# A change to a kernel

A Trainium2 kernel in Tile. Each change is traced through the code before it is run; then its result is given, and at the end why.

## The inputs

From the reference program:

~~~python
kernel_name = 'mk_adj_ffn_d2_adj_256_08e486'
~~~

The reference program's inputs, by name, type and shape:

~~~text
x: float32 [4096, 256]
adj: int32 [4096, 4096]
L0_gnn_W: float32 [4, 256, 64]
L0_gnn_a1: float32 [4, 64]
L0_gnn_a2: float32 [4, 64]
L0_ffn_ln_w: float32 [256]
L0_ffn_ln_b: float32 [256]
L0_ffn_W: float32 [256, 256]
L0_ffn_b: float32 [256]
L1_gnn_t: float32 []
L1_gnn_W1: float32 [4, 256, 64]
L1_gnn_a1: float32 [4, 128]
L1_gnn_W2: float32 [4, 256, 64]
L1_gnn_a2: float32 [4, 128]
L1_ffn_router_w1: float32 [256, 128]
L1_ffn_router_b1: float32 [128]
L1_ffn_router_w2: float32 [128, 6]
L1_ffn_router_b2: float32 [6]
L1_ffn_expert_w1: float32 [6, 256, 256]
L1_ffn_expert_b1: float32 [6, 256]
L1_ffn_expert_w2: float32 [6, 256, 256]
L1_ffn_expert_b2: float32 [6, 256]
L1_ffn_expert_w3: float32 [6, 256, 256]
L1_ffn_expert_b3: float32 [6, 256]
~~~

## The kernel

This version passes the check below. Lines that stand in the diff are not repeated here, as marked.

~~~python
# ... lines 1 to 3 stand in the diff
from concourse import mybir
from concourse.masks import make_identity
# ... lines 6 to 11 stand in the diff
PSUM = bass.MemoryType.PSUM
DRAM = bass.MemoryType.DRAM
P = 128
C = 256
KC = C // P
H = 4
D = C // H
E = 6
# ... lines 20 to 27 stand in the diff
def gnn_ffn_kernel(ctx: ExitStack, tc: tile.TileContext, a: dict, out: bass.AP):
    nc = tc.nc
    x, adj = a["x"], a["adj"]
    N = x.shape[0]
# ... lines 32 to 53 stand in the diff
        st = pool.tile([P, G, 6], F32, name="ln_st")
        mv = pool.tile([P, G, 2], F32, name="ln_mv")
        for r in range(G):
            nc.vector.bn_stats(st[:, r, :], src[:, r, :])
            nc.vector.bn_aggr(mv[:, r, :], st[:, r, :])
        rstd = pool.tile([P, G], F32, name="ln_rstd")
        nc.gpsimd.tensor_scalar(rstd, mv[:, :, 1], EPS, None, op0=OP.add)
        nc.gpsimd.tensor_tensor(rstd, rstd, mhalf, OP.pow)
        nmr = pool.tile([P, G], F32, name="ln_nmr")
        nc.vector.scalar_tensor_tensor(nmr, mv[:, :, 0], -1.0, rstd, op0=OP.mult, op1=OP.mult)
        for r in range(G):
            nc.gpsimd.tensor_scalar(
                dst[:, r, :], src[:, r, :], rstd[:, r : r + 1], nmr[:, r : r + 1], op0=OP.mult, op1=OP.add
            )
    def transposed(psum, src, name="tp"):
        ps = psum.tile([P, KC, GR], F32, name=name)
        for k in range(KC):
# ... lines 71 to 209 stand in the diff
        bias = one.tile([P, C], F32, name="bias")
        with tc.tile_pool(name="f_prep", bufs=1) as prep, tc.tile_pool(name="f_pps", bufs=1, space=PSUM) as pps:
            ln = prep.tile([2 * KC, P], F32, name="ln")
            nc.sync.dma_start(ln[:KC], a["L0_ffn_ln_w"].rearrange("(k p) -> k p", p=P))
            nc.sync.dma_start(ln[KC:], a["L0_ffn_ln_b"].rearrange("(k p) -> k p", p=P))
            wr = prep.tile([P, KC, C], F32, name="wr")
            nc.sync.dma_start(wr, a["L0_ffn_W"].rearrange("(k p) c -> p k c", p=P))
            nc.scalar.dma_start(bias, bcast_rows(a["L0_ffn_b"]))
            ps = pps.tile([P, 2 * KC], F32, name="ps_ln")
            nc.tensor.transpose(ps, ln, ident[: 2 * KC, : 2 * KC])
            lnT = prep.tile([P, 2 * KC], F32, name="lnT")
            nc.vector.tensor_copy(lnT, ps)
            lbb = prep.tile([P, KC, P], F32, name="lbb")
            nc.vector.tensor_copy(lbb, lnT[:, KC:, None].to_broadcast([P, KC, P]))
            ps = pps.tile([P, KC, C], F32, name="ps_w")
            for k in range(KC):
                for o in range(KC):
                    nc.tensor.transpose(ps[:, k, o * P : (o + 1) * P], wr[:, o, k * P : (k + 1) * P], ident)
            raw = prep.tile([P, KC, C], F32, name="raw")
            nc.vector.tensor_copy(raw, ps)
            ps = pps.tile([P, C], F32, name="ps_b")
            for k in range(KC):
                nc.vector.tensor_scalar(wT[:, k, :], raw[:, k, :], lnT[:, k : k + 1], None, op0=OP.mult)
                nc.tensor.matmul(ps, lbb[:, k, :], raw[:, k, :], start=(k == 0), stop=(k == KC - 1))
            nc.vector.tensor_tensor(bias, ps, bias, OP.add)
        work = scope.enter_context(tc.tile_pool(name="f_work", bufs=6))
        small = scope.enter_context(tc.tile_pool(name="f_small", bufs=8))
        ps_t = scope.enter_context(tc.tile_pool(name="f_pst", bufs=2, space=PSUM))
# ... lines 238 to 244 stand in the diff
                th = work.tile([P, G, C], F32, name="th")
                nc.scalar.activation(th, yg, AF.Tanh)
                nc.vector.scalar_tensor_tensor(th, th, 0.01, yg, op0=OP.mult, op1=OP.add)
                z = work.tile([P, G, C], F32, name="z")
                nc.scalar.activation(z, th, AF.Silu)
                n = work.tile([P, G, C], F32, name="n")
                normalise(small, n, z)
                pt = transposed(ps_t, n)
                nT = work.tile([P, KC, GR], F32, name="nT")
                nc.scalar.copy(nT, pt)
                po = ps_o.tile([P, G, C], F32, name="po")
                for r in range(G):
                    for k in range(KC):
                        nc.tensor.matmul(
                            po[:, r, :],
                            nT[:, k, r * P : (r + 1) * P],
                            wT[:, k, :],
                            start=(k == 0),
                            stop=(k == KC - 1),
                        )
# ... lines 265 to 279 stand in the diff
        rw1 = one.tile([P, KC, RH], F32, name="rw1")
        nc.sync.dma_start(rw1, a["L1_ffn_router_w1"].rearrange("(k p) f -> p k f", p=P))
        rw2 = one.tile([RH, E], F32, name="rw2")
        nc.sync.dma_start(rw2, a["L1_ffn_router_w2"])
        rb2 = one.tile([P, E], F32, name="rb2")
        nc.sync.dma_start(rb2, bcast_rows(a["L1_ffn_router_b2"]))
        ew = []
        for i in range(3):
            t = one.tile([P, E, KC, C], F32, name=f"ew{i}")
            src = a[f"L1_ffn_expert_w{i + 1}"]
            for e in range(E):
                nc.scalar.dma_start(t[:, e], src[e].rearrange("(k p) f -> p k f", p=P))
            ew.append(t)
        b3 = one.tile([E, C], F32, name="b3")
        nc.sync.dma_start(b3, a["L1_ffn_expert_b3"])
        NB = 1 + 2 * E * KC
        br = one.tile([NB, P], F32, name="br")
        nc.sync.dma_start(br[:1], a["L1_ffn_router_b1"][None, :])
        for i in range(2):
            at = 1 + i * E * KC
            nc.sync.dma_start(
                br[at : at + E * KC], a[f"L1_ffn_expert_b{i + 1}"].rearrange("e (k p) -> (e k) p", p=P)
            )
        bT = one.tile([P, NB], F32, name="bT")
        fT = one.tile([P, KC, N], F32, name="fT")
        wts = one.tile([P, NT, E], F32, name="wts")
        wtsT = one.tile([E, N], F32, name="wtsT")
        with tc.tile_pool(name="r_work", bufs=3) as work, tc.tile_pool(name="r_one", bufs=1) as rone, tc.tile_pool(
            name="r_ps", bufs=2, space=PSUM
        ) as psum:
            ps = psum.tile([P, GR], F32, name="ps_r")
            nc.tensor.transpose(ps[:, :NB], br, ident[:NB, :NB])
# ... lines 312 to 319 stand in the diff
                    nc.tensor.matmul(
                        ps[:RH], rw1[:, k, :], fT[:, k, g * GR : (g + 1) * GR], start=(k == 0), stop=(k == KC - 1)
                    )
                rh = work.tile([RH, GR], F32, name="rh")
                nc.scalar.activation(rh, ps[:RH], AF.Relu, bias=bT[:RH, 0:1])
                ps = psum.tile([P, G, E], F32, name="ps_l")
                for r in range(G):
                    nc.tensor.matmul(ps[:, r, :], rh[:, r * P : (r + 1) * P], rw2, start=True, stop=True)
                nc.vector.tensor_tensor(
                    lg[:, g * G : (g + 1) * G, :], ps, rb2[:, None, :].to_broadcast([P, G, E]), OP.add
                )
            def over(t):
                return t[:, :, None].to_broadcast([P, NT, E])
            def best(src, name):
                t = rone.tile([P, NT], F32, name=name)
                nc.vector.tensor_reduce(t, src, axis=AX.X, op=OP.max)
                return t
            nc.vector.tensor_tensor(lg, lg, over(best(lg, "lmax")), OP.subtract)
            nc.scalar.activation(lg, lg, AF.Exp)
            tot = rone.tile([P, NT], F32, name="tot")
            nc.vector.tensor_reduce(tot, lg, axis=AX.X, op=OP.add)
            nc.vector.reciprocal(tot, tot)
            nc.vector.tensor_tensor(lg, lg, over(tot), OP.mult)
            order = rone.tile([P, NT, E], F32, name="order")
            for e in range(E):
                nc.gpsimd.memset(order[:, :, e : e + 1], float(E - e))
            hot, tops = [], []
            for i in range(2):
                tops.append(best(lg, f"top{i}"))
                oh = rone.tile([P, NT, E], F32, name=f"hot{i}")
                nc.vector.tensor_tensor(oh, lg, over(tops[i]), OP.is_equal)
                nc.vector.tensor_tensor(oh, oh, order, OP.mult)
                nc.vector.tensor_tensor(oh, oh, over(best(oh, f"at{i}")), OP.is_equal)
                hot.append(oh)
                if i == 0:
                    nc.vector.scalar_tensor_tensor(lg, oh, -4.0, lg, op0=OP.mult, op1=OP.add)
            w2 = rone.tile([P, NT], F32, name="w2")
            nc.vector.tensor_tensor(w2, tops[1], tops[0], OP.subtract)
            nc.scalar.activation(w2, w2, AF.Exp)
            w1 = rone.tile([P, NT], F32, name="w1")
            nc.vector.tensor_scalar(w1, w2, 1.0, None, op0=OP.add)
            nc.vector.reciprocal(w1, w1)
            nc.vector.tensor_tensor(w2, w2, w1, OP.mult)
            nc.vector.tensor_tensor(wts, hot[0], over(w1), OP.mult)
            nc.vector.tensor_tensor(hot[1], hot[1], over(w2), OP.mult)
            nc.vector.tensor_tensor(wts, wts, hot[1], OP.add)
            for g in range(NG):
                ps = psum.tile([P, GR], F32, name="ps_r")
                for r in range(G):
                    nc.tensor.transpose(ps[:E, r * P : (r + 1) * P], wts[:, g * G + r, :], ident)
                nc.vector.tensor_copy(wtsT[:, g * GR : (g + 1) * GR], ps[:E])
        work = scope.enter_context(tc.tile_pool(name="m_work", bufs=3))
        ps_h = scope.enter_context(tc.tile_pool(name="m_psh", bufs=2, space=PSUM))
        ps_o = scope.enter_context(tc.tile_pool(name="m_pso", bufs=2, space=PSUM))
        for g in range(NG):
            cols = slice(g * GR, (g + 1) * GR)
            acc = work.tile([P, G, C], F32, name="acc")
            po = ps_o.tile([P, G, C], F32, name="po")
# ... lines 378 to 384 stand in the diff
                    ph = ps_h.tile([P, KC, GR], F32, name="ph")
                    for o in range(KC):
                        for k in range(KC):
                            nc.tensor.matmul(
                                ph[:, o, :],
                                ew[i][:, e, k, o * P : (o + 1) * P],
                                src[:, k, :],
                                start=(k == 0),
                                stop=(k == KC - 1),
                            )
                    src = work.tile([P, KC, GR], F32, name=f"h{i}")
                    for o in range(KC):
                        b = 1 + (i * E + e) * KC + o
                        if i == 0:
                            nc.scalar.activation(src[:, o, :], ph[:, o, :], AF.Relu, bias=bT[:, b : b + 1])
                        else:
                            nc.vector.tensor_scalar(
                                src[:, o, :], ph[:, o, :], bT[:, b : b + 1], 0.0, op0=OP.add, op1=OP.max
                            )
                po = ps_o.tile([P, G, C], F32, name="po")
                for r in range(G):
                    for k in range(KC):
                        nc.tensor.matmul(
                            po[:, r, :],
                            src[:, k, r * P : (r + 1) * P],
                            ew[2][:, e, k, :],
                            start=(k == 0),
                            stop=(k == KC - 1),
                        )
                for r in range(G):
                    t = g * G + r
                    nc.vector.scalar_tensor_tensor(
                        acc[:, r, :], po[:, r, :], wts[:, t, e : e + 1], acc[:, r, :], op0=OP.mult, op1=OP.add
                    )
            nc.sync.dma_start(rows_of(out, g), acc)
_INS = [
    "x", "adj", "L0_gnn_W", "L0_gnn_a1", "L0_gnn_a2", "L0_ffn_ln_w", "L0_ffn_ln_b", "L0_ffn_W", "L0_ffn_b",
    "L1_gnn_W1", "L1_gnn_a1", "L1_gnn_W2", "L1_gnn_a2",
    "L1_ffn_router_w1", "L1_ffn_router_b1", "L1_ffn_router_w2", "L1_ffn_router_b2",
    "L1_ffn_expert_w1", "L1_ffn_expert_b1", "L1_ffn_expert_w2", "L1_ffn_expert_b2",
    "L1_ffn_expert_w3", "L1_ffn_expert_b3",
]
def kernel(**inputs):
    import numpy as _np
    import concourse.bacc as _bacc
    from concourse.bass_utils import run_bass_kernel_spmd as _run
    nc = _bacc.Bacc("TRN2", target_bir_lowering=False, num_devices=1)
    arrays, args = {}, {}
    for name in _INS:
        v = _np.ascontiguousarray(inputs[name])
        arrays[f"in_{name}_dram"] = v
        args[name] = nc.dram_tensor(
            f"in_{name}_dram", v.shape, mybir.dt.from_np(v.dtype), kind="ExternalInput"
        ).ap()
    out = nc.dram_tensor("out_0_dram", arrays["in_x_dram"].shape, F32, kind="ExternalOutput").ap()
    with tile.TileContext(nc) as tc:
        gnn_ffn_kernel(tc, args, out)
    r = _run(nc, [arrays], core_ids=[0])
    return r.results[0]["out_0_dram"]
~~~

## The check

Each version is built for the chip and then run in the instruction-level simulator with its race detector on. The run must end, and the outputs must be finite and agree with the reference within bounds. A version can fail by a data race, a semaphore race, a deadlock, NaN or inf, wrong values, a read of memory that it has not written, or a refusal by the build. The simulator fills memory that was never written with NaN and refuses most reads of bytes that still belong to an earlier tile. Tile gives a tile its slot at its first write; tiles of one tag take their slots in the order in which the code first writes them, while other ready work may be reordered; a deadlock over slots is found when the kernel is built.

## Change 1, to the kernel above

~~~diff
--- before.py
+++ after.py
@@ -1,3 +1,4 @@
+import math
 from contextlib import ExitStack
 import concourse.bass as bass
 import concourse.tile as tile
@@ -6,6 +7,7 @@
 from concourse._compat import with_exitstack
 F32 = mybir.dt.float32
 BF16 = mybir.dt.bfloat16
+F16 = mybir.dt.float16
 AF = mybir.ActivationFunctionType
 OP = mybir.AluOpType
 AX = mybir.AxisListType
@@ -20,8 +22,12 @@
 G = 4
 EPS = 1e-5
 LEAK = 0.2
-NEG = -9.0e15
 FFN_STEPS = 30
+DV = D + 1
+BIG = 2.0**60
+SCALE = 16.0
+LOW = 2.0**11
+TINY = 1e-30
 def bcast_rows(ap, n=P):
     return bass.AP(tensor=ap.tensor, offset=ap.offset, ap=[[0, n]] + [list(x) for x in ap.ap])
 @with_exitstack
@@ -32,22 +38,28 @@
     NT = N // P
     NG = NT // G
     GR = G * P
-    CH = min(2048, N // 2)
-    NCH = N // CH
-    SUB = min(1024, CH)
-    FC = 512
+    NJ = NT // 2
     const = ctx.enter_context(tc.tile_pool(name="const", bufs=1))
     keep = ctx.enter_context(tc.tile_pool(name="keep", bufs=1))
     dram = ctx.enter_context(tc.tile_pool(name="dram", bufs=1, space=DRAM))
     ident = const.tile([P, P], F32, name="ident")
     make_identity(nc, ident)
+    ident16 = const.tile([P, P], BF16, name="ident16")
+    nc.gpsimd.tensor_copy(ident16, ident)
+    mone = const.tile([P, 1], F32, name="mone")
+    nc.gpsimd.memset(mone, -1.0)
+    ones8 = const.tile([2 * H, P], F32, name="ones8")
+    nc.gpsimd.memset(ones8, 1.0)
+    lnscale = const.tile([P, 1], F32, name="lnscale")
+    nc.gpsimd.memset(lnscale, math.log(SCALE))
     mhalf = const.tile([P, G], F32, name="mhalf")
     nc.gpsimd.memset(mhalf, -0.5)
-    feat = keep.tile([P, NT * C], F32, name="feat")
-    xT = feat.rearrange("p (k n) -> p k n", k=KC)
-    xr = feat.rearrange("p (t c) -> p t c", c=C)
-    edges = dram.tile([N, N], BF16, name="edges")
+    edges = dram.tile([NT, P, N], BF16, name="edges")
+    fd = dram.tile([2 * H, N], F32, name="fd")
+    x1d = dram.tile([N, C], F32, name="x1d")
     x2d = dram.tile([N, C], F32, name="x2d")
+    h1d = dram.tile([N, C], F32, name="h1d")
+    x3d = dram.tile([N, C], F32, name="x3d")
     def rows_of(t, g):
         return t[g * GR : (g + 1) * GR, :].rearrange("(r p) c -> p r c", p=P)
     def normalise(pool, dst, src):
@@ -71,139 +83,335 @@
             for r in range(G):
                 nc.tensor.transpose(ps[:, k, r * P : (r + 1) * P], src[:, r, k * P : (k + 1) * P], ident)
         return ps
-    def attention(tag, W, a_src, a_dst, first, finish):
+    def turned(q):
+        return q % 2 == 1
+    def attention(tag, src, norm, W, a_src, a_dst, chunks, first, finish):
+        starts = [sum(chunks[:c]) for c in range(len(chunks))]
+        CM = max(chunks)
         with ExitStack() as scope:
             lay = scope.enter_context(tc.tile_pool(name=f"{tag}_lay", bufs=1))
-            hh = lay.tile([P, NT, C], F32, name="hh")
-            f1 = lay.tile([P, NT, H], F32, name="f1")
-            f2 = lay.tile([P, H, N], F32, name="f2")
-            with tc.tile_pool(name=f"{tag}_prep", bufs=1) as prep, tc.tile_pool(
-                name=f"{tag}_pps", bufs=3, space=PSUM
-            ) as pps:
-                w = prep.tile([P, KC, C + H], F32, name="w")
+            vals = lay.tile([P, NT, H, 2, 2, DV], F16, name="vals")
+            r = lay.tile([P, NT, H], F32, name="r")
+            f2b = lay.tile([P, NT, H], F32, name="f2b")
+            hs = lay.tile([P, 1, H, DV], F32, name="hs")
+            mask = scope.enter_context(tc.tile_pool(name=f"{tag}_mask", bufs=4))
+            made = scope.enter_context(tc.tile_pool(name=f"{tag}_made", bufs=2))
+            masks, arow, stage = {}, {}, {}
+            def load_mask(c, g):
+                n0, w = starts[c] * P, chunks[c] * P
+                m = masks[c, g] = mask.tile([P, 8, CM * P], BF16, name="m")
+                nc.sync.dma_start(
+                    m[:, :, :w], edges[g * 8 : (g + 1) * 8, :, n0 : n0 + w].rearrange("j p n -> p j n")
+                )
+            def load_rows(c, j):
+                nt = chunks[c]
+                arow[c, j] = made.tile([P, CM, 2 * P], BF16, name="ar", bufs=3)
+                nc.gpsimd.dma_start(
+                    arow[c, j][:, :nt, :],
+                    adj[starts[c] * P : (starts[c] + nt) * P, j * P : (j + 2) * P].rearrange("(t p) n -> p t n", p=P),
+                )
+            def turn(pool, c, j):
+                nt = chunks[c]
+                tp = pool.tile([P, 8 * P], BF16, name="tp_m")
+                for t in range(nt):
+                    nc.tensor.transpose(
+                        tp[:, t * P : (t + 1) * P], arow[c, j - j % 2][:, t, (j % 2) * P : (j % 2 + 1) * P], ident16
+                    )
+                return tp
+            def to_mask(dst, tp, c, j):
+                w = chunks[c] * P
+                if turned(j // 2):
+                    nc.vector.tensor_scalar(dst[:, :w], tp[:, :w], 0.0, -1.0, op0=OP.is_le, op1=OP.add)
+                else:
+                    nc.vector.tensor_scalar(dst[:, :w], tp[:, :w], 0.0, None, op0=OP.is_gt)
+            def first_masks(pool, j):
+                g = j // 8
+                if j % 8 == 0:
+                    masks[0, g] = mask.tile([P, 8, CM * P], BF16, name="m")
+                for jj in (j, j + 1):
+                    to_mask(masks[0, g][:, jj % 8, :], turn(pool, 0, jj), 0, jj)
+                if j % 8 == 6:
+                    w = chunks[0] * P
+                    nc.sync.dma_start(
+                        edges[g * 8 : (g + 1) * 8, :, :w].rearrange("j p n -> p j n"), masks[0, g][:, :, :w]
+                    )
+            with ExitStack() as ps:
+                prep = ps.enter_context(tc.tile_pool(name=f"{tag}_prep", bufs=1))
+                work = ps.enter_context(tc.tile_pool(name=f"{tag}_pw", bufs=2))
+                ps_t = ps.enter_context(tc.tile_pool(name=f"{tag}_ppt", bufs=1, space=PSUM))
+                ps_f = ps.enter_context(tc.tile_pool(name=f"{tag}_ppf", bufs=1, space=PSUM))
+                ps_h = ps.enter_context(tc.tile_pool(name=f"{tag}_pph", bufs=1, space=PSUM))
+                ps_m = ps.enter_context(tc.tile_pool(name=f"{tag}_ppm", bufs=1, space=PSUM))
+                if first:
+                    for j in range(0, 6, 2):
+                        load_rows(0, j)
+                else:
+                    load_mask(0, 0)
+                w = prep.tile([P, KC, C + 2 * H], F32, name="w")
                 for k in range(KC):
-                    nc.sync.dma_start(
+                    nc.scalar.dma_start(
                         w[:, k, :C].rearrange("p (h o) -> p h o", h=H),
                         W[:, k * P : (k + 1) * P, :].rearrange("h p o -> p h o"),
                     )
                 ab = prep.tile([P, 2, H, D], F32, name="ab")
                 nc.scalar.dma_start(ab[:, 0], bcast_rows(a_src))
                 nc.scalar.dma_start(ab[:, 1], bcast_rows(a_dst))
-                wa = prep.tile([P, KC, H], F32, name="wa")
-                wab = prep.tile([P, KC, H, P], F32, name="wab")
                 prod = prep.tile([P, 2, H, D], F32, name="prod")
                 for k in range(KC):
                     wk = w[:, k, :C].rearrange("p (h o) -> p h o", h=H)
                     for s in range(2):
                         nc.vector.tensor_tensor(prod[:, s], wk, ab[:, s], OP.mult)
-                    nc.vector.tensor_reduce(w[:, k, C:], prod[:, 0], axis=AX.X, op=OP.add)
-                    nc.vector.tensor_reduce(wa[:, k, :], prod[:, 1], axis=AX.X, op=OP.add)
-                    nc.vector.tensor_copy(wab[:, k], wa[:, k, :, None].to_broadcast([P, H, P]))
-                for t in range(NT):
-                    ps = pps.tile([P, C + H], F32, name="ps_h")
+                    nc.vector.tensor_reduce(
+                        w[:, k, C:].rearrange("p (s h) -> p s h", s=2), prod, axis=AX.X, op=OP.add
+                    )
+                xT = prep.tile([P, KC, N], F32, name="xT")
+                xs = prep.tile([P, KC, NG], F32, name="xs")
+                f8 = ps_f.tile([P, 2 * NT, 2 * H], F32, name="f8")[:, :NT, :]
+                for g in range(NG):
+                    t = work.tile([P, G, C], F32, name="t", bufs=3)
+                    nc.sync.dma_start(t, rows_of(src, g))
+                    if norm:
+                        n = work.tile([P, G, C], F32, name="n", tag="nv")
+                        normalise(work, n, t)
+                    else:
+                        n = t
+                    pt = transposed(ps_t, n)
                     for k in range(KC):
-                        nc.tensor.matmul(
-                            ps, xT[:, k, t * P : (t + 1) * P], w[:, k, :], start=(k == 0), stop=(k == KC - 1)
+                        nc.scalar.activation(
+                            xT[:, k, g * GR : (g + 1) * GR],
+                            pt[:, k, :],
+                            AF.Identity,
+                            bias=0.0 if norm else mone,
+                            accum_out=xs[:, k, g : g + 1],
                         )
-                    nc.scalar.copy(hh[:, t, :], ps[:, :C])
-                    nc.vector.tensor_copy(f1[:, t, :], ps[:, C:])
-                for h in range(H):
-                    for c in range(N // FC):
-                        ps = pps.tile([P, FC], F32, name="ps_f")
+                    for tt in range(g * G, (g + 1) * G):
                         for k in range(KC):
                             nc.tensor.matmul(
-                                ps, wab[:, k, h, :], xT[:, k, c * FC : (c + 1) * FC], start=(k == 0), stop=(k == KC - 1)
+                                f8[:, tt, :],
+                                xT[:, k, tt * P : (tt + 1) * P],
+                                w[:, k, C:],
+                                start=(k == 0),
+                                stop=(k == KC - 1),
                             )
-                        dst = f2[:, h, c * FC : (c + 1) * FC]
-                        if c % 2:
-                            nc.scalar.copy(dst, ps)
+                    if first:
+                        first_masks(ps_m, 2 * g)
+                        load_rows(0, 2 * g + 6)
+                    elif g % 2 == 1:
+                        load_mask(0, g // 2) if g > 1 else None
+                fs = prep.tile([P, NT, 2 * H], F32, name="fs")
+                nc.scalar.copy(fs, f8)
+                for k in range(2):
+                    pt = ps_t.tile([P, KC, GR], F32, name="tp")
+                    nc.tensor.transpose(
+                        pt[:, 0, :P], fs[:, k * NT // 2 : (k + 1) * NT // 2, :].rearrange("p t s -> p (t s)"), ident
+                    )
+                    rt = work.tile([P, P], F32, name="rt")
+                    nc.scalar.copy(rt, pt[:, 0, :P])
+                    nc.sync.dma_start(
+                        fd[:, k * N // 2 : (k + 1) * N // 2].rearrange("s (t p) -> t s p", p=P), rt
+                    )
+                fm = prep.tile([P, 2 * H], F32, name="fm")
+                nc.vector.tensor_reduce(fm, f8.rearrange("p t s -> p s t"), axis=AX.X, op=OP.max)
+                pt = ps_t.tile([P, KC, GR], F32, name="tp")
+                nc.tensor.transpose(pt[: 2 * H, 0, :P], fm, ident)
+                fx = prep.tile([2 * H, 1], F32, name="fx")
+                nc.vector.tensor_reduce(fx, pt[: 2 * H, 0, :P], axis=AX.X, op=OP.max)
+                dm = prep.tile([2 * H, 2 * H], F32, name="dm")
+                nc.vector.tensor_scalar(dm, ident[: 2 * H, : 2 * H], fx, None, op0=OP.mult)
+                pt = ps_t.tile([P, KC, GR], F32, name="tp")
+                nc.tensor.matmul(pt[:, 0, : 2 * H], ones8, dm, start=True, stop=True)
+                mb = prep.tile([P, 1, H], F32, name="mb")
+                nc.vector.tensor_copy(mb[:, 0, :], pt[:, 0, H : 2 * H])
+                bd = prep.tile([P, 2, NT, H], F32, name="bd")
+                gm = prep.tile([P, NT, H], F32, name="gm")
+                nc.vector.tensor_tensor(gm, fs[:, :, H:], mb.to_broadcast([P, NT, H]), OP.subtract)
+                nc.scalar.activation(bd[:, 0], gm, AF.Exp, bias=lnscale)
+                nc.scalar.activation(bd[:, 1], gm, AF.Exp, bias=lnscale, scale=LEAK)
+                for q in range(NJ):
+                    if turned(q):
+                        nc.gpsimd.tensor_scalar(
+                            bd[:, 1, 2 * q : 2 * q + 2, :], bd[:, 1, 2 * q : 2 * q + 2, :], -1.0, None, op0=OP.mult
+                        )
+                nc.vector.tensor_tensor(r, fs[:, :, :H], mb.to_broadcast([P, NT, H]), OP.add)
+                nc.scalar.activation(r, r, AF.Exp, scale=1.0 - LEAK)
+                nc.gpsimd.tensor_scalar(f2b, fs[:, :, H:], BIG, None, op0=OP.mult)
+                xt = prep.tile([P, KC], F32, name="xt")
+                nc.vector.tensor_reduce(xt, xs, axis=AX.X, op=OP.add)
+                xsb = prep.tile([P, KC, P], F32, name="xsb")
+                nc.gpsimd.tensor_copy(xsb, xt[:, :, None].to_broadcast([P, KC, P]))
+                for g in range(NG):
+                    ph = ps_h.tile([P, G, 512], F32, name="ph")
+                    for i in range(G):
+                        t = g * G + i
+                        for k in range(KC):
+                            nc.tensor.matmul(
+                                ph[:, i, :C],
+                                xT[:, k, t * P : (t + 1) * P],
+                                w[:, k, :C],
+                                start=(k == 0),
+                                stop=(k == KC - 1),
+                            )
+                    for part in range(2):
+                        b = bd[:, part, g * G : (g + 1) * G, :, None]
+                        v = work.tile([P, G, H, DV], F32, name="v", tag="nv")
+                        nc.vector.tensor_tensor(
+                            v[:, :, :, :D],
+                            ph[:, :, :C].rearrange("p i (h o) -> p i h o", h=H),
+                            b.to_broadcast([P, G, H, D]),
+                            OP.mult,
+                        )
+                        nc.gpsimd.tensor_copy(v[:, :, :, D : D + 1], b)
+                        hi = vals[:, g * G : (g + 1) * G, :, part, 0, :]
+                        nc.scalar.copy(hi, v)
+                        nc.vector.tensor_tensor(v, v, hi, OP.subtract)
+                        nc.scalar.activation(vals[:, g * G : (g + 1) * G, :, part, 1, :], v, AF.Copy, scale=LOW)
+                    if first:
+                        first_masks(ps_m, 2 * (g + NG))
+                        if 2 * (g + NG) + 6 < NT:
+                            load_rows(0, 2 * (g + NG) + 6)
+                pt = ps_t.tile([P, KC, GR], F32, name="tp")
+                for k in range(KC):
+                    nc.tensor.matmul(pt[:, 0, :C], xsb[:, k, :], w[:, k, :C], start=(k == 0), stop=(k == KC - 1))
+                nc.scalar.activation(
+                    hs[:, 0, :, :D], pt[:, 0, :C].rearrange("p (h o) -> p h o", h=H), AF.Copy, scale=TINY
+                )
+                nc.gpsimd.memset(hs[:, 0, :, D : D + 1], TINY * N)
+            fpool = scope.enter_context(tc.tile_pool(name=f"{tag}_f", bufs=2))
+            work = scope.enter_context(tc.tile_pool(name=f"{tag}_work", bufs=2))
+            ps_o = scope.enter_context(tc.tile_pool(name=f"{tag}_pso", bufs=1, space=PSUM))
+            ps_m = scope.enter_context(tc.tile_pool(name=f"{tag}_psm", bufs=1, space=PSUM)) if first else None
+            units = [(c, h, q) for c in range(len(chunks)) for h in range(H) for q in range(NJ)]
+            f1b, steps, accs = {}, {}, {}
+            def load_f1(c, h):
+                n0, w = starts[c] * P, chunks[c] * P
+                f1b[c, h] = fpool.tile([P, CM * P], F32, name="f1b")
+                nc.sync.dma_start(f1b[c, h][:, :w], bcast_rows(fd[h, n0 : n0 + w]))
+            def step_of(c, h, q):
+                w = chunks[c] * P
+                st = steps[c, h, q] = work.tile([P, 2, CM * P], BF16, name="st", bufs=3)
+                for s in range(2):
+                    nc.scalar.activation(
+                        st[:, s, :w], f1b[c, h][:, :w], AF.Relu, bias=f2b[:, 2 * q + s, h : h + 1], scale=BIG
+                    )
+            def sums(c, h):
+                u = work.tile([P, CM, 2, DV], F32, name="u", bufs=1)
+                for i0, n, acc in accs.pop((c, h)):
+                    both = acc[:, :n, : 4 * DV].rearrange("p i (b s c) -> p i b s c", b=2, s=2)
+                    lo = work.tile([P, 4, 2, DV], F32, name="lo")
+                    nc.scalar.activation(lo[:, :n], both[:, :, :, 1, :], AF.Copy, scale=1.0 / LOW)
+                    nc.vector.tensor_tensor(u[:, i0 : i0 + n], both[:, :, :, 0, :], lo[:, :n], OP.add)
+                return u
+            def close(c, h, u):
+                nt, t0 = chunks[c], starts[c]
+                v = work.tile([P, CM, DV], F32, name="v", bufs=1)
+                nc.vector.tensor_tensor(
+                    v[:, :nt], u[:, :nt, 0, :], r[:, t0 : t0 + nt, h : h + 1].to_broadcast([P, nt, DV]), OP.mult
+                )
+                nc.vector.tensor_tensor(v[:, :nt], v[:, :nt], u[:, :nt, 1, :], OP.add)
+                yield
+                nc.vector.tensor_tensor(v[:, :nt], v[:, :nt], hs[:, :, h, :].to_broadcast([P, nt, DV]), OP.add)
+                z = work.tile([P, CM, 1], F32, name="z")
+                nc.vector.reciprocal(z[:, :nt], v[:, :nt, D : D + 1])
+                o = work.tile([P, CM, D], F32, name="o", bufs=1)
+                nc.vector.tensor_tensor(o[:, :nt], v[:, :nt, :D], z[:, :nt].to_broadcast([P, nt, D]), OP.mult)
+                e = work.tile([P, CM, D], F32, name="e", bufs=1)
+                nc.scalar.activation(e[:, :nt], o[:, :nt], AF.Exp)
+                yield
+                finish(t0, nt, h, o[:, :nt], e[:, :nt], work)
+            todo = []
+            def make(c):
+                n0, w = starts[c] * P, chunks[c] * P
+                load_rows(c, 0)
+                load_rows(c, 2)
+                for j in range(NT):
+                    if j % 2 == 0:
+                        st = made.tile([P, 2, CM * P], BF16, name="ms")
+                        if j + 4 < NT:
+                            load_rows(c, j + 4)
+                    tp = turn(ps_m, c, j)
+                    yield
+                    to_mask(st[:, j % 2, :], tp, c, j)
+                    if j % 2 == 1:
+                        nc.sync.dma_start(
+                            edges[j - 1 : j + 1, :, n0 : n0 + w].rearrange("j p n -> p j n"), st[:, :, :w]
+                        )
+                    if j < NT - 4:
+                        yield
+            load_f1(0, 0)
+            step_of(*units[0])
+            closing, making = None, None
+            for at, (c, h, q) in enumerate(units):
+                nt, w = chunks[c], chunks[c] * P
+                if q == 0 and h == 0 and first and c + 1 < len(chunks):
+                    making = make(c + 1)
+                if q == 4 and at + NJ < len(units):
+                    load_f1(*units[at + NJ - 4][:2])
+                if at + 1 < len(units):
+                    step_of(*units[at + 1])
+                m = masks[c, q // 4][:, 2 * (q % 4) : 2 * (q % 4) + 2, :w]
+                st = steps.pop((c, h, q))
+                m1 = work.tile([P, 2, CM * P], BF16, name="m1", bufs=3)
+                nc.vector.tensor_tensor(
+                    m1[:, :, :w], st[:, :, :w], m, OP.logical_and if turned(q) else OP.min
+                )
+                if not turned(q):
+                    m2 = work.tile([P, 2, CM * P], BF16, name="m2")
+                    nc.vector.tensor_tensor(m2[:, :, :w], m, m1[:, :, :w], OP.subtract)
+                if making is not None:
+                    next(making, None)
+                if q == 0:
+                    if at:
+                        pc, ph_ = units[at - 1][:2]
+                        closing = close(pc, ph_, sums(pc, ph_))
+                    half = [4, nt - 4] if nt > 6 else [nt // 2, nt - nt // 2]
+                    accs[c, h] = [
+                        (0, half[0], ps_o.tile([P, 4, 512], F32, name="acc0")),
+                        (half[0], half[1], ps_o.tile([P, CM - 4, 512], F32, name="acc1")),
+                    ]
+                    where = [(acc, k) for _, n, acc in accs[c, h] for k in range(n)]
+                elif q in (2, 4, 6) and closing is not None:
+                    next(closing, None)
+                for s in range(2):
+                    j = 2 * q + s
+                    v = vals[:, j, h].rearrange("p b s c -> p (b s c)")
+                    for i in range(nt):
+                        acc, k = where[i]
+                        rows = slice(i * P, (i + 1) * P)
+                        if turned(q):
+                            ops = [(m1, slice(0, 4 * DV)), (m, slice(2 * DV, 4 * DV))]
                         else:
-                            nc.vector.tensor_copy(dst, ps)
-            mask = scope.enter_context(tc.tile_pool(name=f"{tag}_mask", bufs=2))
-            score = scope.enter_context(tc.tile_pool(name=f"{tag}_score", bufs=5))
-            work = scope.enter_context(tc.tile_pool(name=f"{tag}_work", bufs=2))
-            small = scope.enter_context(tc.tile_pool(name=f"{tag}_small", bufs=4))
-            ps_t = scope.enter_context(tc.tile_pool(name=f"{tag}_pst", bufs=3, space=PSUM))
-            ps_o = scope.enter_context(tc.tile_pool(name=f"{tag}_pso", bufs=2, space=PSUM))
-            ready = []
-            for it in range(NT):
-                rows = slice(it * P, (it + 1) * P)
-                m = mask.tile([P, N], BF16, name="m")
-                if first:
-                    nc.gpsimd.dma_start(m, adj[rows, :])
-                    nc.vector.tensor_scalar(m, m, 0.0, NEG, op0=OP.is_le, op1=OP.mult)
-                    nc.sync.dma_start(edges[rows, :], m)
-                else:
-                    nc.sync.dma_start(m, edges[rows, :])
-                po = ps_o.tile([P, H, D], F32, name="po")
-                den = small.tile([P, NCH, H], F32, name="den")
-                for h in range(H):
-                    if h == 1 and ready:
-                        finish(*ready.pop(), work, ps_t)
-                    top = small.tile([P, NCH], F32, name="top")
-                    ss = []
-                    for c in range(NCH):
-                        cols = slice(c * CH, (c + 1) * CH)
-                        s = score.tile([P, CH], F32, name="s")
-                        nc.gpsimd.tensor_tensor(s, m[:, cols], f2[:, h, cols], OP.add)
-                        nc.vector.tensor_scalar(
-                            s, s, f1[:, it, h : h + 1], None, op0=OP.add, op1=OP.max, accum_out=top[:, c : c + 1]
-                        )
-                        nc.vector.scalar_tensor_tensor(s, s, LEAK, s, op0=OP.mult, op1=OP.max)
-                        ss.append(s)
-                    neg = small.tile([P, 1], F32, name="neg")
-                    nc.vector.tensor_scalar(neg, top[:, 0:1], top[:, 1:2], -1.0, op0=OP.max, op1=OP.mult)
-                    ntop = small.tile([P, 1], F32, name="ntop")
-                    nc.vector.scalar_tensor_tensor(ntop, neg, LEAK, neg, op0=OP.mult, op1=OP.min)
-                    for c, s in enumerate(ss):
-                        nc.scalar.activation(s, s, AF.Exp, bias=ntop, scale=1.0, accum_out=den[:, c, h : h + 1])
-                        for q in range(CH // SUB):
-                            pt = ps_t.tile([P, SUB], F32, name="pt")
-                            for b in range(SUB // P):
-                                at = q * SUB + b * P
-                                nc.tensor.transpose(pt[:, b * P : (b + 1) * P], s[:, at : at + P], ident)
-                            wT = work.tile([P, SUB], F32, name="wT", bufs=2)
-                            nc.scalar.copy(wT, pt)
-                            for b in range(SUB // P):
-                                j = (c * CH + q * SUB) // P + b
-                                nc.tensor.matmul(
-                                    po[:, h, :],
-                                    wT[:, b * P : (b + 1) * P],
-                                    hh[:, j, h * D : (h + 1) * D],
-                                    start=(j == 0),
-                                    stop=(j == NT - 1),
-                                )
-                dsum = small.tile([P, H], F32, name="dsum")
-                nc.vector.tensor_tensor(dsum, den[:, 0, :], den[:, 1, :], OP.add)
-                nc.vector.reciprocal(dsum, dsum)
-                v = work.tile([P, H, D], F32, name="v")
-                nc.vector.tensor_tensor(v, po, dsum[:, :, None].to_broadcast([P, H, D]), OP.mult)
-                e = work.tile([P, H, D], F32, name="e")
-                nc.vector.tensor_scalar(e, v, 0.0, None, op0=OP.min)
-                nc.scalar.activation(e, e, AF.Exp)
-                nc.vector.tensor_scalar(e, e, -1.0, None, op0=OP.add)
-                nc.vector.scalar_tensor_tensor(v, v, 0.0, e, op0=OP.max, op1=OP.add)
-                ready.append((it, v.rearrange("p h d -> p (h d)")))
-            finish(*ready.pop(), work, ps_t)
-    def add_rows(src):
-        def finish(it, u, work, ps_t):
-            old = work.tile([P, C], F32, name="old")
-            nc.scalar.dma_start(old, src[it * P : (it + 1) * P, :])
-            nc.vector.tensor_tensor(xr[:, it, :], u, old, OP.add)
+                            ops = [(m1, slice(0, 2 * DV)), (m2, slice(2 * DV, 4 * DV))]
+                        for n, (lhs, cols) in enumerate(ops):
+                            nc.tensor.matmul(
+                                acc[:, k, cols],
+                                lhs[:, s, rows],
+                                v[:, cols],
+                                start=(j == 0 and n == 0),
+                                stop=(j == NT - 1 and n == 1),
+                                skip_group_check=True,
+                            )
+                if h == H - 1 and q % 4 == 3 and c + 1 < len(chunks):
+                    load_mask(c + 1, q // 4)
+            closing = close(c, h, sums(c, h))
+            for _ in closing:
+                pass
+    def to_rows(dst, src=None):
+        def finish(t, n, h, u, e, work):
+            def block(x):
+                return x[t * P : (t + n) * P, h * D : (h + 1) * D].rearrange("(r p) d -> p r d", p=P)
+            if src is None:
+                nc.vector.tensor_scalar(u, u, 0.0, None, op0=OP.max)
+            else:
+                old = work.tile([P, 8, D], F32, name="old", bufs=1)
+                nc.sync.dma_start(old[:, :n], block(src))
+                nc.vector.scalar_tensor_tensor(u, u, 0.0, old[:, :n], op0=OP.max, op1=OP.add)
+            res = work.tile([P, 8, D], F32, name="res", bufs=1)
+            nc.vector.scalar_tensor_tensor(res[:, :n], e, 1.0, u, op0=OP.min, op1=OP.add)
+            nc.sync.dma_start(block(dst), res[:, :n])
         return finish
-    def to_columns(it, u, work, ps_t):
-        pt = ps_t.tile([P, SUB], F32, name="pt")
-        for k in range(KC):
-            nc.tensor.transpose(pt[:, k * P : (k + 1) * P], u[:, k * P : (k + 1) * P], ident)
-        nc.vector.tensor_copy(xT[:, :, it * P : (it + 1) * P], pt[:, :C].rearrange("p (k i) -> p k i", k=KC))
-    with tc.tile_pool(name="in", bufs=3) as pool, tc.tile_pool(name="in_ps", bufs=2, space=PSUM) as psum:
-        for g in range(NG):
-            t = pool.tile([P, G, C], F32, name="t")
-            nc.sync.dma_start(t, rows_of(x, g))
-            n = pool.tile([P, G, C], F32, name="n")
-            normalise(pool, n, t)
-            nc.scalar.copy(xT[:, :, g * GR : (g + 1) * GR], transposed(psum, n))
-    attention("g0", a["L0_gnn_W"], a["L0_gnn_a1"], a["L0_gnn_a2"], True, add_rows(x))
+    attention(
+        "g0", x, True, a["L0_gnn_W"], a["L0_gnn_a1"], a["L0_gnn_a2"], [7, 7, 6, 6, 6], True, to_rows(x1d, x)
+    )
     with ExitStack() as scope:
         one = scope.enter_context(tc.tile_pool(name="f_one", bufs=1))
         wT = one.tile([P, KC, C], F32, name="wT")
@@ -238,7 +446,9 @@
         ps_o = scope.enter_context(tc.tile_pool(name="f_pso", bufs=2, space=PSUM))
         y = one.tile([P, NT, C], F32, name="y")
         for g in range(NG):
-            normalise(small, y[:, g * G : (g + 1) * G, :], xr[:, g * G : (g + 1) * G, :])
+            t = work.tile([P, G, C], F32, name="t")
+            nc.sync.dma_start(t, rows_of(x1d, g))
+            normalise(small, y[:, g * G : (g + 1) * G, :], t)
         for _ in range(FFN_STEPS):
             for g in range(NG):
                 yg = y[:, g * G : (g + 1) * G, :]
@@ -265,15 +475,23 @@
                 nc.vector.tensor_tensor(yg, po, bias[:, None, :].to_broadcast([P, G, C]), OP.add)
         for g in range(NG):
             yg = y[:, g * G : (g + 1) * G, :]
-            nc.vector.tensor_tensor(yg, yg, xr[:, g * G : (g + 1) * G, :], OP.add)
+            t = work.tile([P, G, C], F32, name="t")
+            nc.sync.dma_start(t, rows_of(x1d, g))
+            nc.vector.scalar_tensor_tensor(yg, yg, -1.0, t, op0=OP.add, op1=OP.add)
             nc.sync.dma_start(rows_of(x2d, g), yg)
-        for g in range(NG):
-            n = work.tile([P, G, C], F32, name="n")
-            normalise(small, n, y[:, g * G : (g + 1) * G, :])
-            nc.scalar.copy(xT[:, :, g * GR : (g + 1) * GR], transposed(ps_t, n))
     for n, name in enumerate(("L1_gnn_W1", "L1_gnn_W2")):
         av = a[f"L1_gnn_a{n + 1}"]
-        attention(f"g{n + 1}", a[name], av[:, :D], av[:, D:], False, add_rows(x2d) if n else to_columns)
+        attention(
+            f"g{n + 1}",
+            h1d if n else x2d,
+            not n,
+            a[name],
+            av[:, :D],
+            av[:, D:],
+            [8, 8, 8, 8],
+            False,
+            to_rows(x3d, x2d) if n else to_rows(h1d),
+        )
     with ExitStack() as scope:
         one = scope.enter_context(tc.tile_pool(name="m_one", bufs=1))
         RH = a["L1_ffn_router_w1"].shape[1]
@@ -312,8 +530,10 @@
             nc.vector.tensor_copy(bT, ps[:, :NB])
             lg = rone.tile([P, NT, E], F32, name="lg")
             for g in range(NG):
+                t = work.tile([P, G, C], F32, name="t")
+                nc.sync.dma_start(t, rows_of(x3d, g))
                 n = work.tile([P, G, C], F32, name="n")
-                normalise(work, n, xr[:, g * G : (g + 1) * G, :])
+                normalise(work, n, t)
                 nc.scalar.copy(fT[:, :, g * GR : (g + 1) * GR], transposed(psum, n))
                 ps = psum.tile([P, GR], F32, name="ps_r")
                 for k in range(KC):
@@ -378,7 +598,9 @@
             for r in range(G):
                 at = g * GR + r * P
                 nc.tensor.matmul(po[:, r, :], wtsT[:, at : at + P], b3, start=True, stop=True)
-            nc.vector.tensor_tensor(acc, po, xr[:, g * G : (g + 1) * G, :], OP.add)
+            t = work.tile([P, G, C], F32, name="t")
+            nc.sync.dma_start(t, rows_of(x3d, g))
+            nc.vector.scalar_tensor_tensor(acc, po, -1.0, t, op0=OP.add, op1=OP.add)
             for e in range(E):
                 src = fT[:, :, cols]
                 for i in range(2):
~~~

### Trace

1. The hunks, in order.
- Imports and constants: `math`, `F16`, `DV = 65`, `BIG`, `SCALE`, `LOW`, `TINY`; `NEG` goes.
- Setup: `NJ`, `ident16`, `mone`, `ones8`, `lnscale`; `feat` goes; `edges` becomes [NT, P, N]; DRAM tiles `fd`, `x1d`, `h1d`, `x3d`.
- `attention` rewritten: SBUF tags `vals`, `m` (4 slots), `ar` (3), `ms`, `nv`, `st`, `m1`, `m2`; PSUM tags `tp`, `f8`, `ph`, `tp_m`, `acc0`, `acc1`; `to_rows` replaces both finishers.
- FFN, router and experts read `x1d` and `x3d` from DRAM, with a `-1.0` added.

2. Shapes. The chunks sum to 32, so N = 4096, NT = 32, NG = 8, NJ = 16, GR = 512, and 64 units per chunk.

3. PSUM banks. Prep: `tp` 4 KiB = 2 banks, `f8` [64, 8] fp32 = 1, `ph` = 4, `tp_m` 1024 bf16 = 1; total 8. Main loop in g0: `acc0` 4, `acc1` CM−4 = 3, `tp_m` 1; total 8. In g1 and g2: 4 + 4. Each `acc[:, k]` is one bank, 260 columns used. All fit.

4. SBUF, prep phase of g1 (CM = 8, `norm` true), bytes per partition.
- `lay`: `vals` 32·4·2·2·65·2 = 66560, plus 512, 512, 1056 = 68640.
- `mask`: 4 × 16384 = 65536. `made` is unused.
- `prep`: `xT` 32768, `w` 2112, `ab` 2048, `prod` 2048, `fs` 1024, `bd` 1024, `xsb` 1024, `gm` 512, small tiles 224 = 42784.
- `pw`: `t` 12288, `nv` 8320, `rt` 1024, `ln_*` 384 = 22016.
- `const` 1344. Sum 200320, under about 212992.

g0 prep: `mask` 57344, `ar` 10752, `ms` 7168, sum 210048. Margin is about 2900 bytes, so it fits.

5. SBUF, main phase of g2: 68640 + 65536 + 1344, `f1b` 8192, `st` 12288, `m1` 12288, `m2` 8192, `u` 4160, `lo` 4160, `v` 2080, `z` 64, `o`, `e`, `old`, `res` 8192 = 195136. For g0: 68640 + 57344 + 17920 + 1344 + 7168 + 10752 + 10752 + 7168 + 3648 + 4160 + 1824 + 64 + 3584 + 4096 = 198464. Both fit.

6. Are all masks written before the unit loop reads them?
- g0, chunk 0: rows j = 0, 2, 4 are preloaded. The first loop runs `first_masks` for j = 0..14 and loads 6..20. The second runs j = 16..30 and loads 22..30. Each load follows the use that frees its slot among three.
- g1: `load_mask(0, 0)`, then `g // 2` for g = 3, 5, 7 gives 1, 2, 3; four slots.
- Later chunks: `load_mask(c + 1, q // 4)` stands at h = 3, q = 3, 7, 11, 15, after the last matmul on the slot it takes over. No slot cycle arises.

7. Does `make` finish its stores to `edges` before `load_mask` reads them? The yields number 28·2 + 4 = 60, so call 61 runs `to_mask` and the store for j = 31. For j < 28 the store happens at call 2j+2. Group 0 (j = 7) is done at call 16 and needed at call 52. Group 2 (j = 23) is done at call 48 and needed at 60. Group 3 is done at 61 and needed at 64. `making` is set before the first `next` of the chunk. Every store precedes its read.

8. `f1b` and `close`. At q = 4, `units[at + 12]` is the q = 0 unit of the next head, loaded before `step_of` at q = 15. `close` has two yields, and the calls at q = 2, 4, 6 run it through `finish`. `sums` pops the accumulators before `acc0` and `acc1` are allocated again. The halves are [4, 3], [3, 3] and [4, 4], within the `lo` depth of 4.

9. PSUM accumulation. At j = 0 (q = 0, unturned), n = 0 has `start` and writes columns 0..129. The Trainium skill, page "PSUM — Partial Sum Buffer", says that this clears the written bits of the whole bank and that a later matmul overwrites where the bit is clear. So n = 1 overwrites columns 130..259, and everything later adds. In `f8` and `po` each group of two k-matmuls closes before the next `start`.

10. The store to `fd`. `rt` has 128 partitions indexed (t, s) = 16 × 8. The destination is `"s (t p) -> t s p"`, shape [16, 8, 128]. The flat order agrees: partition t·8+s lands in `fd[s, t·128...]`. The dimensions differ from [128, 128], and the Trainium skill does not say how differently split sides are checked at build. This is an open risk of refusal, not a finding.

11. Mask algebra. `st` = Relu(2^60·(f1+f2)), finite in bf16.
- Unturned: m is 0 or 1, `m1 = min(st, m)`, `m2 = m − m1`.
- Turned: `is_le − 1` gives −1 on an edge and 0 elsewhere, and `logical_and` gives m1 = 1. With `bd[:, 1]` negated, part 1 sums m1·(−D) + (−1)(−D) = (edge − m1)·D. `turned(j // 2)` agrees with `turned(q)`.
- The Trainium skill, page "DVE: scalar operands, raw-bit mode, write accounting and state across instructions", warns that −0.0 counts as true for logical ops. m off an edge is 1 − 1 = +0. Whether Relu can return −0.0 is not stated; that would spoil turned pairs.

12. Weights. Positive branch: r·b = 16·exp(0.8(f1+M) + f2 − M). Negative branch: 16·exp(0.2(f2−M)). Their common factor is exp(−0.2f1 − 0.2M), which normalisation removes. Column D carries the denominator, and `hs` supplies the mean for empty rows. The fp16 high part is at most 16·|h|. The low part times 2048 has the same size, so it overflows only for |h| near 4000. Underflow matters only when f2 spreads by more than about 20.

13. The offset of one. `max(u, 0) + min(e, 1)` is ELU + 1. `x1d` carries +1: LayerNorm ignores it, and the FFN residual adds −1. `h1d` carries +1, removed by `bias=mone` when `norm` is false; `xs` sums the corrected values. `x3d` is `x2d` + ELU + 1, corrected in `acc`. `e` takes Exp of unclamped `o`, which needs o > 88 to overflow.

14. Operand legality. The casting DMA from `adj` is issued from GpSimd, as the Trainium skill, page "DMA: Bandwidth & Descriptors", requires. No GpSimd operand lies in PSUM: `v`, `bd`, `fs`, `xt`, `hs` are in SBUF. Each vector op takes at most one PSUM tensor. The bf16 transposes write aligned runs of 128 elements. The matmuls pair a bf16 stationary operand with an fp16 moving one; the Trainium skill does not say whether mixed types are refused.

15. Weighing. No race, slot cycle, unwritten read or algebra error was found. The remaining risks, in order of being met: build refusal (the `fd` store shapes, mixed bf16/fp16 matmul, the tight g0 prep space), then value drift from fp16 range or a −0.0 from Relu. The riskiest access is `load_mask(c + 1, 3)` reading `edges`; `if j < NT - 4: yield` closes it by finishing `make` at call 61 of 64. The forecast is a pass, with moderate confidence.

Verdict before the run: it passes the check (chance of passing: 57 in 100).

### Result

The version passed the check. It also gave the right result on a Trainium2 chip.

## Why change 1 passed

A near version read memory that it had not written, or went out of bounds:

~~~text
RuntimeError: Attempt to read data for psum tensor acc0_6288 (id: 136) accessed memory that's potentially conflicting with
  - acc0_5629 (line 369, id: 126)
~~~

From that version to this one:

~~~diff
--- before.py
+++ after.py
@@ -113,5 +113,5 @@
             def turn(pool, c, j):
                 nt = chunks[c]
-                tp = pool.tile([P, CM * P], BF16, name="tp_m")
+                tp = pool.tile([P, 8 * P], BF16, name="tp_m")
                 for t in range(nt):
                     nc.tensor.transpose(
@@ -121,7 +121,8 @@
             def to_mask(dst, tp, c, j):
                 w = chunks[c] * P
-                nc.vector.tensor_scalar(
-                    dst[:, :w], tp[:, :w], 0.0, -1.0 if turned(j // 2) else 1.0, op0=OP.is_gt, op1=OP.mult
-                )
+                if turned(j // 2):
+                    nc.vector.tensor_scalar(dst[:, :w], tp[:, :w], 0.0, -1.0, op0=OP.is_le, op1=OP.add)
+                else:
+                    nc.vector.tensor_scalar(dst[:, :w], tp[:, :w], 0.0, None, op0=OP.is_gt)
             def first_masks(pool, j):
                 g = j // 8
@@ -166,5 +167,5 @@
                 xT = prep.tile([P, KC, N], F32, name="xT")
                 xs = prep.tile([P, KC, NG], F32, name="xs")
-                f8 = ps_f.tile([P, NT, 2 * H], F32, name="f8")
+                f8 = ps_f.tile([P, 2 * NT, 2 * H], F32, name="f8")[:, :NT, :]
                 for g in range(NG):
                     t = work.tile([P, G, C], F32, name="t", bufs=3)
@@ -294,8 +295,6 @@
                     )
             def sums(c, h):
-                nt = chunks[c]
                 u = work.tile([P, CM, 2, DV], F32, name="u", bufs=1)
-                for i0, acc in accs.pop((c, h)):
-                    n = min(nt - i0, acc.shape[1])
+                for i0, n, acc in accs.pop((c, h)):
                     both = acc[:, :n, : 4 * DV].rearrange("p i (b s c) -> p i b s c", b=2, s=2)
                     lo = work.tile([P, 4, 2, DV], F32, name="lo")
@@ -367,8 +366,8 @@
                     half = [4, nt - 4] if nt > 6 else [nt // 2, nt - nt // 2]
                     accs[c, h] = [
-                        (0, ps_o.tile([P, 4, 512], F32, name="acc0")),
-                        (half[0], ps_o.tile([P, CM - 4, 512], F32, name="acc1")),
+                        (0, half[0], ps_o.tile([P, 4, 512], F32, name="acc0")),
+                        (half[0], half[1], ps_o.tile([P, CM - 4, 512], F32, name="acc1")),
                     ]
-                    where = [(accs[c, h][i][1], k) for i in range(2) for k in range(half[i])]
+                    where = [(acc, k) for _, n, acc in accs[c, h] for k in range(n)]
                 elif q in (2, 4, 6) and closing is not None:
                     next(closing, None)
~~~

The tightest place is `sums`, which reads the PSUM accumulators for g0's chunks of six tiles. There `half` is [3, 3], while `acc0` has four banks, so matmuls write only `acc0[:, 0:3]`.

The near version computed `n = min(nt - i0, acc.shape[1])`. For `acc0` with `nt` = 6 that is min(6, 4) = 4, so `both = acc[:, :n, : 4 * DV]` also covered the fourth bank. No matmul of this tile writes it. With `bufs=1` on `ps_o`, that bank still held bytes of an earlier `acc0`, likely the last one from a seven-tile chunk, which used all four banks. The message names this pair of tiles: `acc0_6288` read against `acc0_5629`. Seven- and eight-tile chunks gave n equal to `half`, so only six-tile chunks were exposed.

The rule comes from the check and the message: most reads of bytes that still belong to an earlier tile are refused, this one among them.

This version stores the count with the tile, `(0, half[0], ps_o.tile(...))`, and both `where` and `for i0, n, acc in accs.pop((c, h))` use it, so reads cover exactly the banks written. On the chip the near version's extra row `u[:, 3]` would likely be overwritten by the `acc1` pass (not run).

The trace in hindsight. Steps 8 and 9 decided it. Step 8 listed the halves [4, 3], [3, 3], [4, 4] but tested them only against the depth of `lo`; it did not state that `n` limits the read to written banks. One count is off: with the 32-byte padding that step 4 uses for its other small tiles, `const` takes 512 + 256 + 512 + 3 · 32 = 1376 bytes, not 1344, so the totals in steps 4 and 5 are 32 bytes short, which changes no conclusion. The space totals in steps 4 and 5 rest on an assumed padding and on a limit of about 212992 bytes; the build settles that they fit. The result also settles the open doubts of steps 10, 11 and 14: the `fd` store and the bf16 by fp16 matmuls build, and the chip run shows that `logical_and` on the Relu output gave right values for these inputs.

To carry over. When a PSUM tile is sized for the largest chunk and a smaller chunk fills only some of its banks, check for every chunk size that the evacuating read uses the same count as the matmuls that write. A count derived again from the tile's shape can reach a bank that still holds an earlier tile's bytes.
